# A change to a kernel

A Trainium2 kernel in raw Bass. Each change is traced through the code before it is run; then its result is given, and at the end why.

## The inputs

From the reference program:

~~~python
kernel_name = 'mk_decoder_postln_d1_seqx_r4_02fa18'
~~~

The reference program's inputs, by name, type and shape:

~~~text
x: float32 [32, 256, 256]
ctx_1024: float32 [32, 77, 256]
L0_attn_qkv_w: float32 [48, 256]
L0_attn_qkv_b: float32 [48]
L0_attn_proj_w: float32 [256, 256]
L0_attn_proj_b: float32 [256]
L0_ffn_bn_gamma: float32 [256]
L0_ffn_bn_beta: float32 [256]
L0_ffn_w_q: float32 [2048, 256]
L0_ffn_keys_p: float32 [8, 64, 2, 128]
L0_ffn_down: float32 [16384, 256]
L0_ffn_up: float32 [16384, 256]
~~~

## The kernel

This version passes the check below. Parts that the changes do not touch are left out, as marked.

~~~python
from contextlib import ExitStack
import concourse.bass as bass
from concourse import mybir
F32 = mybir.dt.float32
I32 = mybir.dt.int32
U32 = mybir.dt.uint32
ALU = mybir.AluOpType
ACT = mybir.ActivationFunctionType
AX = mybir.AxisListType
P = 128
BIG = 1e30
TINY = 1e-30
EPS = 1e-5
def decoder_layer(nc, x, xT, ctx_rows_d, ctx_cols_d, wqkvT_d, bqkv_d, projT_d, projb_d, gamma_d, beta_d, wq_d,
                  keysT_d, table_d, out_d):
    NB, S2, C = ctx_rows_d.shape
    T = x.shape[0] // NB
    NT = T // P
    CC = C // P
    HS = wqkvT_d.shape[1] // 3
    NHEAD = C // HS
# ... lines 22 to 26 left out
    NG = 4
    RG = (S2 + NG - 1) // NG
    RP = NG * RG
    W = T + 1
    assert NB == P // NG and C == T == 2 * P and W2 == 2 * C and NK == 64 and KD == P and NH == 8
    ctx = ExitStack()
    with ctx:
        def sb(name, shape, dt=F32):
            return ctx.enter_context(nc.sbuf_tensor(name, shape, dt))
        def sem(name):
# ... lines 37 to 43 stand in the diff
        GAP = 32
        gamma = sb("gamma", [P, CC])
        beta = sb("beta", [P, CC])
        keymap = sb("keymap", [P, CC, NPH * NK])
        bn_mv = sb("bn_mv", [P, CC, 2])
        bn_scale = sb("bn_scale", [P, CC])
        bn_shift = sb("bn_shift", [P, CC])
        bn_tmp = sb("bn_tmp", [P, CC])
        eps_col = sb("eps_col", [P, 1])
        x2_tile = sb("x2_tile", [P, 2, 2, C])
        DN = NK * NK // P * C
# ... lines 55 to 63 stand in the diff
        keymap_done = sem("keymap_done")
        x_in = [sem(f"x_in{i}") for i in range(2)]
        p_in = sem("p_in")
        xT_in = [sem(f"xT_in{i}") for i in range(2)]
        qkv_mm = sem("qkv_mm")
        qk_ready = sem("qk_ready")
        vT_ready = sem("vT_ready")
# ... lines 71 to 78 left out
        sum_done = sem("sum_done")
        var_ready = sem("var_ready")
        std_ready = sem("std_ready")
        x1_ready = sem("x1_ready")
        x1_out = [sem(f"x1_out{i}") for i in range(2)]
        x1T_mm = sem("x1T_mm")
        x1T_ready = sem("x1T_ready")
        ctxm2_ready = sem("ctxm2_ready")
        sq_ready = sem("sq_ready")
        dist_mm = sem("dist_mm")
# ... lines 89 to 95 stand in the diff
        entry_done = sem("entry_done")
        jumps_done = sem("jumps_done")
        path_done = sem("path_done")
        bounds_mm = sem("bounds_mm")
        bounds_ready = sem("bounds_ready")
        x1_in = [sem(f"x1_in{i}") for i in range(2)]
        mask_ready = sem("mask_ready")
# ... lines 103 to 145 left out
        ctx_rows = early.enter_context(nc.sbuf_tensor("ctx_rows", [S2, NB, C], F32))
        ctx_norm = early.enter_context(nc.sbuf_tensor("ctx_norm", [RP, NB], F32))
# ... lines 148 to 150 left out
        wqkv = early.enter_context(nc.sbuf_tensor("wqkv", [P, CC, 2 * GAP + HS], F32))
        bias = early.enter_context(nc.sbuf_tensor("bias", [2 * GAP + HS, 1], F32))
        proj = early.enter_context(nc.sbuf_tensor("proj", [P, C], F32))
        ones = early.enter_context(nc.sbuf_tensor("ones", [P, RP], F32))
        fold = early.enter_context(nc.sbuf_tensor("fold", [P, NB], F32))
        bn = early.enter_context(nc.sbuf_tensor("bn", [P, CC, NB, 6], F32))
        def loop(eng, start, end):
            return nc.Fori(start, end, engines=bass.OrderedEngineSet([eng.engine]), hint_back_edge=True)
        def rest(eng, spare):
            eng.sem_inc(spare, 1)
        def later(b, n):
            return not (isinstance(b, int) and b < n)
        def pipeline(eng, stages, peel, unroll=2, total=NB):
            def step(i, lane):
                for stage, lag, *lanes in stages:
                    if lag is None:
                        stage()
                        continue
                    b = i - lag
                    if not isinstance(b, int) or 0 <= b < total:
                        stage(b, (lane - lag) % (lanes[0] if lanes else 2))
            for i in range(peel):
                step(i, i)
            with loop(eng, 0, (total - peel) // unroll) as j:
                for u in range(unroll):
                    step(j * unroll + (peel + u), peel + u)
            for i in range(total, total + max(lag or 0 for _, lag, *_ in stages)):
                step(i, i)
        def dmas(b, par):
            return 8 * (b - par) + 16
        with ExitStack() as st:
# ... lines 182 to 188 stand in the diff
            qT = sa("qT", [P, 2, T])
            kT = sa("kT", [P, 2, T])
            vT = sa("vT", [P, 2, T])
            v_sb = sa("v_sb", [P, 2, NT, P])
            weiT = sa("weiT", [P, 2, 3, P])
            headT = sa("headT", [P, 2, T])
            y1 = sa("y1", [P, 2, NT, C])
            st1 = sa("st1", [P, 2, NT, 6])
            mv1 = sa("mv1", [P, 2, NT, 2])
            sd1 = sa("sd1", [P, 2, NT])
            rs1 = sa("rs1", [P, 2, NT])
            x1_sb = sa("x1_sb", [P, 2, NT, C])
            x1T = sa("x1T", [P, 2, CC, T])
# ... lines 202 to 208 stand in the diff
            ps_attn = bank[3][:, :].rearrange("p (t c) -> p t c", t=NT)
            ps_x1T = bank[4][:, :].rearrange("p (c t) -> p c t", c=CC)
            ps_dist = bank[5][0:RP, 0:T]
            block = st.enter_context(nc.Block())
            xb = x.rearrange("(b t p) c -> b p t c", b=NB, t=NT)
            x1b = x1_d.rearrange("(b t p) c -> b p t c", b=NB, t=NT)
            xTb = xT.rearrange("(k p) (b t) -> b p k t", k=CC, b=NB)
            @block.sync
            def _(sp):
# ... lines 218 to 235 stand in the diff
                def load_x(b, par):
                    if later(b, 2):
                        sp.wait_ge(sum_done, b - 1)
                    sp.dma_start(x_sb[:, par], one(xb, b)).then_inc(x_in[par], 16)
# ... lines 240 to 272 stand in the diff
                pool.drain()
                pool.affine_select(out=ident[:, :], in_=ident[:, :], compare_op=ALU.not_equal, fill=1.0, base=0,
                                   pattern=[[-1, P]], channel_multiplier=1)
                pool.affine_select(out=causal[:, :, :], in_=causal[:, :, :], compare_op=ALU.is_ge, fill=0.0,
                                   base=0, pattern=[[0, NT], [1, P]], channel_multiplier=-1)
                pool.drain()
                pool.nop().then_inc(consts, 1)
                def squares(b, par):
                    pool.wait_ge(x1T_ready, b + 1)
                    pool.tensor_tensor(x1sq[:, :, :], x1T[:, par], x1T[:, par], ALU.mult)
                    pool.drain()
                    if later(b, 2):
                        pool.wait_ge(dist_mm, b - 1)
                    pool.tensor_tensor(x1sum[:, par, :], x1sq[:, 0, :], x1sq[:, 1, :], ALU.add).then_inc(sq_ready, 1)
                    pool.drain()
                pipeline(pool, [(squares, 0)], 2)
            @block.tensor
            def _(pe):
                def qkv(b, par):
                    pe.wait_ge(xT_in[par], dmas(b, par))
                    if later(b, 1):
                        pe.wait_ge(vT_ready, b)
                    for c in range(CC):
                        mm = pe.matmul(ps_qkv, wqkv[:, c, :], xT_sb[:, par, c, :], start=(c == 0), stop=(c == CC - 1))
# ... lines 297 to 302 stand in the diff
                        mm = pe.transpose(ps_v[:, t, :], vT[:, par, t * P:(t + 1) * P], ident[:, :])
                    mm.then_inc(v_mm, 1)
                def wei(b, par):
                    pe.wait_ge(qk_ready, b + 1)
                    if later(b, 1):
                        pe.wait_ge(weio_ready, b)
                    pe.matmul(ps_wei[:, 0, :], kT[:, par, P:T], qT[:, par, P:T], start=True, stop=True)
                    pe.matmul(ps_wei[:, 1:3, :].rearrange("p k t -> p (k t)"), kT[:, par, 0:P], qT[:, par, :],
                              start=True, stop=True).then_inc(wei_mm, 1)
                def head(b, par):
                    pe.wait_ge(v_ready, b + 1)
                    pe.wait_ge(weid_ready, b + 1)
                    pe.wait_ge(weio_ready, b + 1)
                    if later(b, 1):
                        pe.wait_ge(head_ready, b)
                    pe.matmul(ps_head, v_sb[:, par, 0, :], weiT[:, par, 1:3, :].rearrange("p k t -> p (k t)"),
                              start=True, stop=False)
                    pe.matmul(ps_head[:, P:T], v_sb[:, par, 1, :], weiT[:, par, 0, :], start=False, stop=True)\
                        .then_inc(head_mm, 1)
# ... lines 322 to 328 stand in the diff
                        mm = pe.matmul(ps_attn[:, t, :], headT[:, par, t * P:(t + 1) * P], proj[:, :],
                                       start=True, stop=True)
                    mm.then_inc(attn_mm, 1)
                def turn_x1(b, par):
                    pe.wait_ge(x1_ready, b + 1)
                    if later(b, 1):
                        pe.wait_ge(x1T_ready, b)
                    for c in range(CC):
# ... lines 337 to 340 left out
                def dist(b, par):
                    pe.wait_ge(ctxm2_ready, b + 1)
                    pe.wait_ge(x1T_ready, b + 1)
                    if later(b, 1):
                        pe.wait_ge(dist_ready, b)
                    for c in range(CC):
# ... lines 347 to 364 stand in the diff
                        .then_inc(vT_ready, 1)
                def wei_off(b, par):
                    act.wait_ge(weid_ready, b + 1)
                    act.wait_ge(wei_mm, b + 1)
                    if later(b, 2):
                        act.wait_ge(head_mm, b - 1)
                    act.activation(weiT[:, par, 2, :], ps_wei[:, 2, :], ACT.Copy).then_inc(weio_ready, 1)
                def x1_cols(b, par):
                    act.wait_ge(x1T_mm, b + 1)
                    if later(b, 2):
                        act.wait_ge(dist_mm, b - 1)
# ... lines 376 to 389 stand in the diff
                    if later(b, 2):
                        act.wait_ge(attn_mm, b - 1)
                    act.activation(headT[0:HS, par, :], ps_head[0:HS], ACT.Copy).then_inc(head_ready, 1)
                def std(b, par):
                    act.wait_ge(var_ready, b + 1)
                    act.activation(sd1[:, par, :], mv1[:, par, :, 1], ACT.Sqrt, bias=eps_col[:, :])\
                        .then_inc(std_ready, 1)
# ... lines 397 to 405 stand in the diff
                    dve.wait_ge(v_mm, b + 1)
                    if later(b, 2):
                        dve.wait_ge(head_mm, b - 1)
                    dve.tensor_copy(v_sb[:, par, :, 0:HS], ps_v[:, :, 0:HS]).then_inc(v_ready, 1)
                def wei_diag(b, par):
                    dve.wait_ge(wei_mm, b + 1)
                    if later(b, 2):
                        dve.wait_ge(head_mm, b - 1)
                    dve.tensor_tensor(weiT[:, par, 0:2, :], ps_wei[:, 0:2, :], causal[:, :, :], ALU.mult)\
                        .then_inc(weid_ready, 1)
                def dist(b, par):
                    dve.wait_ge(dist_mm, b + 1)
                    if later(b, 2):
                        dve.wait_ge(dist_out[par], dmas(b, par) - 16)
                    dve.tensor_scalar(dist_sb[:, par, :], ps_dist, ctx_norm[:, bass.ds(b, 1)], TINY, ALU.add, ALU.max)\
                        .then_inc(dist_ready, 1)
                def residual(b, par):
                    dve.wait_ge(attn_mm, b + 1)
                    dve.wait_ge(x_in[par], dmas(b, par))
                    dve.tensor_tensor(y1[:, par], ps_attn, x_sb[:, par], ALU.add).then_inc(sum_done, 1)
                def recip(b, par):
                    dve.wait_ge(std_ready, b + 1)
                    dve.reciprocal(rs1[:, par, :], sd1[:, par, :])
                def settle():
                    dve.drain()
                def stats(b, par):
                    for t in range(NT):
                        dve.bn_stats(out=st1[:, par, t, :], in_=y1[:, par, t, :])
                def aggr(b, par):
# ... lines 435 to 437 left out
                def scale(b, par):
                    if later(b, 2):
                        dve.wait_ge(x1_out[par], dmas(b, par) - 16)
                        dve.wait_ge(x1T_mm, b - 1)
                    for t in range(NT):
                        last = dve.tensor_scalar(x1_sb[:, par, t, :], y1[:, par, t, :], mv1[:, par, t, 0:1],
# ... lines 444 to 470 stand in the diff
            entry = shared[:, 2 * RG * T:3 * RG * T]
            picked = sw("picked", [P, 2, T])
            path = sw("path", [P, RG + 1])
            steps = sw("steps", [P, T])
            lo_hi = sw("lo_hi", [P, 2, RP])
            bounds = sw("bounds", [RP, 2, NB])
            wq_rows = sw("wq_rows", [P, NPH, C])
            keysT = sw("keysT", [P, NPH, NK])
            below = sw("below", [S2, 2, T])
            mask = sw("mask", [S2, 2, T])
            x1_sb = sw("x1_again", [P, 2, NT, C])
# ... lines 482 to 486 left out
            x2_sb = sw("x2_sb", [P, 2, NT, C])
            ps_bounds = bank[0][0:RP, 0:2 * NB].rearrange("p (a b) -> p a b", a=2)
            ps_warp = [bank[i][:, :].rearrange("p (t c) -> p t c", t=NT) for i in (1, 2, 5, 6)]
            ps_x2T = [bank[3 + i][:, :].rearrange("p (c t) -> p c t", c=CC) for i in range(2)]
            ps_key = [bank[4 + i] for i in range(4)]
            x1b = x1_d.rearrange("(b t p) c -> b p t c", b=NB, t=NT)
            x2b = x2_d.rearrange("(b t p) c -> b p t c", b=NB, t=NT)
            acc3 = acc[:, :].rearrange("p (r w) -> p r w", w=W)
            best3 = best[:, :].rearrange("p (r t) -> p r t", t=T)
            left3 = is_left[:, :].rearrange("p (r t) -> p r t", t=T)
            entry3 = entry[:, :].rearrange("p (r t) -> p r t", t=T)
            SCALE = 2.0 * T
            MID, END = RG // 2, 3 * RG // 4
            ps_dn = [bank[5 + i][:, :].rearrange("p (k c e) -> p k c e", k=CC, c=2) for i in range(2)]
            by_parity = table_d[0:NK * NK].rearrange("(h j b) w -> b h j w", b=2, j=NK // 2)
# ... lines 502 to 510 stand in the diff
                    return ap[bass.ds(b, 1)].rearrange("a p t c -> (a p) t c")
                def load(b, par):
                    if later(b, 2):
                        sp.wait_ge(warp_mm, b - 1)
                    sp.dma_start(x1_sb[:, par], one(x1b, b)).then_inc(x1_in[par], 16)
                def store(b, par):
# ... lines 517 to 520 left out
                for i in range(4):
                    some = slice(8 * i, 8 * (i + 1))
                    for b in range(2):
                        sp.dma_start(dn[P // 2 * b:P // 2 * (b + 1), some, :], by_parity[b][:, some, 0:C])\
                            .then_inc(dn_in[i], 16)
                pipeline(sp, [(load, 0), (store, 3)], 6)
                for par in range(2):
                    sp.wait_ge(x2_out[par], 16 * NB // 2)
                for n in range(2):
                    sp.dma_start(x2_tile[:, n], x2_d[n * 2 * P:(n + 1) * 2 * P].rearrange("(a p) c -> p a c", a=2))\
                        .then_inc(x2_in[n], 16)
            @block.gpsimd
            def _(pool):
                pool.memset(acc3[:, :, 0:1], BIG)
                pool.memset(acc[0:NB, 1:W], BIG)
# ... lines 536 to 541 stand in the diff
                pool.drain()
                pool.memset(lo_hi[:, :, :], 0.0)
                pool.memset(path[:, :], 0.0)
                pool.drain()
                pool.nop().then_inc(table_init, 1)
                pool.wait_ge(entry_done, 1)
                pool.tensor_copy(best3[:, MID:END, 0:1], entry3[:, MID:END, 0:1])
                pool.tensor_tensor(best3[:, MID:END, 1:T], entry3[:, MID:END, 1:T], entry3[:, MID:END, 0:T - 1], ALU.subtract)
                pool.drain()
                pool.nop().then_inc(jumps_done, 1)
                pool.wait_ge(bounds_ready, 1)
                def masks(b, par):
                    if later(b, 2):
                        pool.wait_ge(warp_mm, b - 1)
                    pool.tensor_scalar(mask[:, par, :], iota[0:S2, :], bounds[0:S2, 0, b:b + 1], None, ALU.is_ge)
                    pool.tensor_scalar(below[:, par, :], iota[0:S2, :], bounds[0:S2, 1, b:b + 1], None, ALU.is_le)
                    pool.drain()
                    pool.tensor_tensor(mask[:, par, :], mask[:, par, :], below[:, par, :], ALU.mult).then_inc(mask_ready, 1)
                for b in range(NB):
                    masks(b, b % 2)
            @block.scalar
            def _(act):
                act.activation(steps[:, :], iota[:, :], ACT.Copy, scale=1.0 / SCALE).then_inc(steps_ready, 1)
# ... lines 565 to 572 left out
                act.activation(bounds[:, :, :], ps_bounds[:, :, :], ACT.Copy, scale=SCALE).then_inc(bounds_ready, 1)
                def std(b, par):
                    act.wait_ge(var2_ready, b + 1)
                    act.activation(sd2[:, par, :], mv2[:, par, :, 1], ACT.Sqrt, bias=eps_col[:, :])\
                        .then_inc(std2_ready, 1)
                def norm(b, lane):
                    par = lane % 2
                    act.wait_ge(shift2_ready, b + 1)
                    if later(b, 2):
                        act.wait_ge(x2_out[par], dmas(b, par) - 16)
                        act.wait_ge(x2T_mm, b - 1)
                    for t in range(NT):
                        last = act.activation(x2_sb[:, par, t, :], ps_warp[lane][:, t, :], ACT.Identity,
                                              scale=rs2[:, par, t:t + 1], bias=nb2[:, par, t:t + 1])
                    last.then_inc(x2_ready, 1)
                pipeline(act, [(norm, 4, 4), (std, 3)], 8, unroll=4)
                act.wait_ge(bnvar_ready, 1)
                act.activation(bn_tmp[:, :], bn_mv[:, :, 1], ACT.Sqrt, bias=eps_col[:, :]).then_inc(bnstd_ready, 1)
            @block.tensor
            def _(pe):
                pe.wait_ge(wq_in, 32)
                for c in range(CC):
# ... lines 595 to 599 left out
                for q in range(NK // 4):
# ... lines 601 to 604 left out
                    for k in range(CC):
# ... lines 606 to 612 left out
                def warp(b, lane):
                    par = lane % 2
                    pe.wait_ge(mask_ready, b + 1)
                    pe.wait_ge(x1_in[par], dmas(b, par))
                    if later(b, 4):
                        pe.wait_ge(x2_ready, b - 3)
                    for t in range(NT):
                        pe.matmul(ps_warp[lane][:, t, :], mask[:, par, t * P:(t + 1) * P],
                                  ctx_rows[:, bass.ds(b, 1), :].rearrange("s a c -> s (a c)"),
# ... lines 622 to 624 left out
                def turn(b, par):
# ... lines 626 to 628 left out
                    for c in range(CC):
                        for t in range(NT):
                            mm = pe.transpose(ps_x2T[par][:, c, t * P:(t + 1) * P],
                                              x2_sb[:, par, t, c * P:(c + 1) * P], ident[:, :])
                    mm.then_inc(x2T_mm, 1)
                pipeline(pe, [(turn, 4), (warp, 1, 4)], 8, unroll=4)
            @block.vector
            def _(dve):
                dve.wait_ge(table_init, 1)
# ... lines 638 to 644 stand in the diff
                    def row(w, t):
                        dve.tensor_tensor(best[q, bass.ds(t, T)], acc[q, bass.ds(w + 1, T)], acc[q, bass.ds(w, T)],
                                          ALU.min)
                        dve.drain()
                        dve.tensor_tensor_scan(acc[q, bass.ds(w + W + 1, T)], best[q, bass.ds(t, T)],
                                               cost[q, bass.ds(t, T)], BIG, ALU.min, ALU.add)
# ... lines 651 to 656 stand in the diff
                dve.drain()
                dve.scalar_tensor_tensor(out=best3, in0=entry3, scalar=-0.75 / SCALE,
                                         in1=steps[:, None, :].to_broadcast([P, RG, T]), op0=ALU.mult, op1=ALU.add)
                dve.drain()
                for lo, hi in ((MID, RG), (0, MID)):
                    rows = slice(lo * T, hi * T)
                    dve.tensor_tensor_scan(entry[:, rows], is_left[:, rows], best[:, rows], 0.0, ALU.add, ALU.min)
                    dve.drain()
                    dve.nop().then_inc(entry_done, 1)
                for lo, hi in ((END, RG), (0, MID)):
# ... lines 667 to 671 left out
                def climb(q, r, t, par):
                    dve.scalar_tensor_tensor(out=picked[q, par, :], in0=steps[q, :], scalar=path[q, bass.ds(r + 1, 1)],
                                             in1=best[q, bass.ds(t, T)], op0=ALU.is_le, op1=ALU.mult,
                                             accum_out=path[q, bass.ds(r, 1)])
                    dve.drain()
                for g in range(NG - 1, -1, -1):
                    q, rows = slice(NB * g, NB * (g + 1)), min(RG, S2 - RG * g)
                    if g == NG - 1:
                        dve.memset(path[q, rows:rows + 1], (T - 1) / SCALE)
                    else:
                        dve.tensor_copy(path[q, RG:RG + 1], path[NB * (g + 1):NB * (g + 2), 0:1])
                    dve.drain()
                    for r in range(rows - 1, -1, -1):
                        climb(q, r, r * T, r % 2)
                for g in range(NG):
                    q, rows = slice(NB * g, NB * (g + 1)), min(RG, S2 - RG * g)
                    for a in range(2):
                        dve.tensor_copy(lo_hi[q, a, RG * g:RG * g + rows], path[q, a:a + rows])
                dve.drain()
                dve.nop().then_inc(path_done, 1)
                def stats(b, lane):
# ... lines 693 to 696 left out
                def aggr(b, par):
                    dve.wait_ge(stats2_done, b + 1)
                    rest(dve, dve_rests)
# ... lines 700 to 702 left out
                def recip(b, par):
                    dve.wait_ge(std2_ready, b + 1)
                    dve.reciprocal(rs2[:, par, :], sd2[:, par, :]).then_inc(rs2_done, 1)
                def shift(b, par):
                    dve.wait_ge(rs2_done, b + 1)
                    rest(dve, dve_rests)
                    dve.scalar_tensor_tensor(out=nb2[:, par, :], in0=mv2[:, par, :, 0], scalar=-1.0,
                                             in1=rs2[:, par, :], op0=ALU.mult, op1=ALU.mult)\
                        .then_inc(shift2_ready, 1)
                def chan_stats(b, par):
                    dve.wait_ge(x2T_mm, b + 1)
                    for c in range(CC):
                        last = dve.bn_stats(out=bn[:, c, bass.ds(b, 1), :].rearrange("p a s -> p (a s)"),
                                            in_=ps_x2T[par][:, c, :])
                    last.then_inc(bn_done, 1)
                pipeline(dve, [(recip, 3), (stats, 2, 4), (shift, 3), (chan_stats, 5), (aggr, 2)], 8, unroll=4)
                dve.drain()
                for c in range(CC):
# ... lines 721 to 724 left out
                dve.drain()
                dve.tensor_tensor(bn_scale[:, :], bn_scale[:, :], gamma[:, :], ALU.mult)
                dve.drain()
                dve.tensor_tensor(bn_tmp[:, :], bn_mv[:, :, 0], bn_scale[:, :], ALU.mult)
                dve.drain()
                dve.tensor_tensor(bn_shift[:, :], beta[:, :], bn_tmp[:, :], ALU.subtract).then_inc(norm_ready, 1)
        early.close()
        with ExitStack() as st:
            def se(name, shape, dt=F32):
                return st.enter_context(nc.sbuf_tensor(name, shape, dt))
# ... lines 735 to 738 left out
            TQ = P // NQ
# ... lines 740 to 742 left out
            up = se("up", [P, NK, C])
            gelh = se("gelh", [P, NK, P])[:, :, :], shared[:, DN:].rearrange("p (l m) -> p l m", m=P)
            hot = se("hot", [P, SLOTS, 2, TQ, NK])
            x2T = se("x2T", [P, 2, CC, 2, P])
            xnT = se("xnT", [P, CC, 2, P])
# ... lines 748 to 761 left out
            yo = se("yo", [P, 2, C])
# ... lines 763 to 765 left out
            ps_xT = bank[7][:, :].rearrange("p (k n) -> p k n", k=CC)
# ... lines 767 to 770 left out
            ps_out = bank[7][:, 0:C], bank[2][:, 0:C]
# ... lines 772 to 783 left out
            def half(i):
                return slice(H2 * i, H2 * (i + 1))
            def scores_of(g, a):
                if isinstance(g, int) and g < 2 and g != a:
                    return ps_score01 if a else ps_score10
                return ps_score[0] if isinstance(g, int) and g == 1 else ps_score[a]
            def vals_of(g):
                return ps_vals0 if isinstance(g, int) and g == 0 else ps_vals
            def within(g, n):
                return not isinstance(g, int) or g + n < GROUPS
            block = st.enter_context(nc.Block())
            @block.sync
            def _(sp):
                def one(ap, g):
                    return ap[bass.ds(g, 1)].rearrange("g p a c -> (g p) a c")
# ... lines 799 to 808 left out
                for c in range(2):
                    sp.dma_start(up[half(c), :, :], rows_d[:, :, C:2 * C]).then_inc(up_in, 16)
# ... lines 811 to 821 left out
            def _(pool):
                def gated(g, par, q):
                    pool.wait_ge(hot_ready, g * NQ + (q + 1))
                    rest(pool, pool_rests)
                    lo = hot[:, q % SLOTS, 1]
                    pool.tensor_tensor(lo, lo, valsT[:, par, 2, TQ * q:TQ * (q + 1), None].to_broadcast([P, TQ, NK]),
                                       ALU.mult).then_inc(gated_ready, 1)
# ... lines 829 to 833 left out
            def _(pe):
                def turn(g, par):
# ... lines 836 to 839 left out
                    if isinstance(g, int) and g == 2:
# ... lines 841 to 843 left out
                    for k in range(CC):
# ... lines 845 to 848 left out
                def score(g, a):
# ... lines 850 to 855 left out
                    for p in range(2):
                        for k in range(CC):
                            mm = pe.matmul(scores_of(g, a)[p][:, :], xnT[:, k, a, :],
                                           keymap[:, k, p * NH * NK:(p + 1) * NH * NK],
                                           start=(k == 0), stop=(k == CC - 1))
                    mm.then_inc(score_mm, 1)
                def turn_vals(g):
                    pe.wait_ge(place_ready, 2 * (g + 1))
                    pe.wait_ge(gate_ready, 2 * (g + 1))
                    if isinstance(g, int) and g < 2:
# ... lines 866 to 873 left out
                def hidden(g, par, q):
# ... lines 875 to 879 left out
                    for i in range(LQ):
                        lo = LQ * q + i
                        for k in range(CC):
                            for c in range(2):
                                mm = pe.matmul(ps_h[q % 2][half(c), i, :], dnT[:, k, lo // 2, half(lo % 2)], x2T[:, par, k, c, :],
                                               start=(k == 0), stop=(k == CC - 1))
                    mm.then_inc(h_mm, 1)
                def coefs(g, n):
# ... lines 888 to 893 left out
                    rest(pe, pe_rests)
# ... lines 895 to 931 left out
                def first(g, par):
# ... lines 933 to 946 left out
                first(0, 0)
                second(0, 0)
                first(1, 1)
                with loop(pe, 0, GROUPS // 2 - 2) as j:
                    for par in range(2):
                        g = 2 * j + (1 + par)
                        second(g, 1 - par)
                        first(g + 1, par)
                for g in range(GROUPS - 3, GROUPS - 1):
                    second(g, g % 2)
                    first(g + 1, (g + 1) % 2)
                second(GROUPS - 1, 1)
            @block.scalar
            def _(act):
                def norm_in(g):
# ... lines 962 to 964 left out
                    rest(act, act_rests)
                    for k in range(CC):
                        last = act.activation(xnT[:, k, :, :].rearrange("p a t -> p (a t)"), ps_xT[:, k, :], ACT.Identity,
                                              scale=bn_scale[:, k:k + 1], bias=bn_shift[:, k:k + 1])
                    last.then_inc(xn_ready, 1)
                def raw_in(g, par):
                    if later(g, 2):
                        act.wait_ge(h_mm, NQ * (g - 1))
                    rest(act, act_rests)
                    act.activation(x2T[:, par].rearrange("p k c m -> p k m c"),
                                   ps_xT.rearrange("p k (m c) -> p k m c", c=2), ACT.Copy).then_inc(x2T_ready, 1)
                def gates(g, a):
# ... lines 977 to 979 left out
                    rest(act, act_rests)
                    act.activation(vals[:, 2, a, :], sel[:, :, :].rearrange("p h k -> p (h k)"), ACT.Sigmoid)\
                        .then_inc(gate_ready, 1)
                def vals_cols(g, par):
                    act.wait_ge(valsT_mm, g + 1)
                    rest(act, act_rests)
                    act.activation(valsT[:, par], vals_of(g), ACT.Copy).then_inc(valsT_ready, 1)
                def gelu(g, par, q):
                    act.wait_ge(h_mm, g * NQ + (q + 1))
                    rest(act, act_rests)
                    act.activation(gelh[par][:, LQ * q:LQ * (q + 1), :], ps_h[q % 2], ACT.Gelu).then_inc(gel_ready, 1)
                def std(g):
                    act.wait_ge(var3_ready, g + 1)
                    rest(act, act_rests)
                    act.activation(sd3[:, :], mv3[:, :, 1], ACT.Sqrt, bias=eps_col[:, :]).then_inc(std3_ready, 1)
# ... lines 995 to 1010 left out
                def step(g, par):
                    for q in range(NQ):
# ... lines 1013 to 1020 left out
                        if q == 3 and later(g, 1):
                            std(g - 1)
# ... lines 1023 to 1026 left out
                std(GROUPS - 1)
            @block.vector
            def _(dve):
                def route(g, a):
                    dve.wait_ge(score_mm, 2 * g + (a + 1))
                    rest(dve, dve_rests)
# ... lines 1033 to 1035 left out
                    dve.drain()
# ... lines 1037 to 1041 left out
                    dve.tensor_tensor(pair[:, :], top[:, 0, :, :, None].to_broadcast([P, NH, K, K]),
                                      top[:, 1, :, None, :].to_broadcast([P, NH, K, K]), ALU.add)
                    dve.drain()
                    if later(g, 1) or a:
                        dve.wait_ge(gate_ready, 2 * g + a)
                        rest(dve, dve_rests)
# ... lines 1048 to 1050 left out
                    dve.drain()
# ... lines 1052 to 1054 left out
                    dve.drain()
# ... lines 1056 to 1058 left out
                    dve.drain()
# ... lines 1060 to 1062 left out
                    dve.drain()
                    for p in range(2):
                        by_head = pick[p].rearrange("p (h k) j -> p h k j", h=NH)
                        dve.tensor_tensor(by_head, by_head, top_i[:, p, :, None, :].to_broadcast([P, NH, K, K]), ALU.mult)
                    dve.drain()
                    if later(g, 1):
                        dve.wait_ge(valsT_mm, g)
                        rest(dve, dve_rests)
                    for p in range(2):
                        last = dve.tensor_reduce(vals[:, p, a, :], pick[p], AX.X, ALU.add)
                    last.then_inc(place_ready, 1)
                    dve.drain()
                def hots(g, par, q):
# ... lines 1076 to 1079 left out
                    rest(dve, dve_rests)
# ... lines 1081 to 1083 left out
                def coefs(g, par, n):
# ... lines 1085 to 1087 left out
                    rest(dve, dve_rests)
                    for a in range(2):
                        some = gelh[par][:, :, H2 * a + TQ * n:H2 * a + TQ * (n + 1)]
                        last = dve.tensor_tensor(some, ps_a[a][:, :].rearrange("p (t l) -> p l t", l=NK), some, ALU.mult)
                    last.then_inc(coef_ready, 1)
                def norm(g):
                    dve.wait_ge(out_mm, g + 1)
                    dve.wait_ge(res_in, 16 * (g + 1))
                    for e in range(2):
                        last = dve.tensor_tensor(yo[:, e, :], ps_out[e], yo[:, e, :], ALU.add)
                    last.then_inc(sum3_done, 1)
                    dve.drain()
                    for e in range(2):
                        dve.bn_stats(out=st3[:, e, :], in_=yo[:, e, :])
                    dve.drain()
# ... lines 1103 to 1105 left out
                def scale(g):
                    dve.wait_ge(std3_ready, g + 1)
                    dve.reciprocal(rs3[:, :], sd3[:, :])
                    dve.drain()
                    for e in range(2):
                        last = dve.tensor_scalar(yo[:, e, :], yo[:, e, :], mv3[:, e, 0:1], rs3[:, e:e + 1],
                                                 ALU.subtract, ALU.mult)
# ... lines 1113 to 1119 left out
                def step(g, par):
                    for n in range(NA):
# ... lines 1122 to 1124 left out
                        if n == 3 and later(g, 1):
                            scale(g - 1)
# ... lines 1127 to 1136 left out
                scale(GROUPS - 1)
def kernel(x, ctx_1024, L0_attn_qkv_w, L0_attn_qkv_b, L0_attn_proj_w, L0_attn_proj_b, L0_ffn_bn_gamma,
# ... lines 1139 to 1143 left out
    B, T, C = x.shape
# ... lines 1145 to 1147 left out
    flat = x.reshape(B * T, C)
    kp = a(L0_ffn_keys_p)
    ins = {
        "x": flat,
        "xT": a(flat.T),
        "ctx_rows": ctx_1024,
        "ctx_cols": a(ctx_1024.transpose(2, 0, 1)),
        "wqkvT": a(a(L0_attn_qkv_w).T),
        "bqkv": a(L0_attn_qkv_b).reshape(3 * hs, 1),
        "projT": a(a(L0_attn_proj_w).reshape(C, C // hs, hs).transpose(2, 0, 1)).reshape(hs, C * (C // hs)),
        "projb": a(L0_attn_proj_b).reshape(1, C),
        "gamma": a(a(L0_ffn_bn_gamma).reshape(C // 128, 128).T),
        "beta": a(a(L0_ffn_bn_beta).reshape(C // 128, 128).T),
# ... lines 1161 to 1166 left out
    for name, v in ins.items():
        arrays[f"in_{name}"] = v
        args.append(nc.dram_tensor(f"in_{name}", v.shape, mybir.dt.from_np(v.dtype), kind="ExternalInput").ap())
    args.append(nc.dram_tensor("out_y", (B * T, C), mybir.dt.float32, kind="ExternalOutput").ap())
    decoder_layer(nc, *args)
    r = run(nc, [arrays], core_ids=[0])
    return r.results[0]["out_y"].reshape(B, T, C)
~~~

## The check

Each version is built for the chip and then run in the instruction-level simulator with its race detector on. The run must end, and the outputs must be finite and agree with the reference within bounds. A version can fail by a data race, a semaphore race, a deadlock, NaN or inf, wrong values, a read of memory that it has not written, or a refusal by the build. The simulator fills memory that was never written with NaN and refuses most reads of bytes that still belong to an earlier tile.

## Change 1, to the kernel above

~~~diff
--- before.py
+++ after.py
@@ -37,7 +37,6 @@
             return ctx.enter_context(nc.semaphore(name))
         x1_d = nc.dram_tensor("x1_scratch", (x.shape[0], C), F32, kind="Internal").ap()
         x2_d = nc.dram_tensor("x2_scratch", (x.shape[0], C), F32, kind="Internal").ap()
-        dist_d = nc.dram_tensor("dist_scratch", (NB, RP * T), F32, kind="Internal").ap()
         bank = [ctx.enter_context(nc.psum_tensor(f"bank{i}", [P, 512], F32)) for i in range(8)]
         ident = sb("ident", [P, P])
         places = sb("places", [P, NK])
@@ -55,9 +54,13 @@
         shared = sb("shared", [P, 2 * DN])
         dnT = shared[:, 0:DN].rearrange("p (k j e) -> p k j e", k=CC, e=P)
         dn = shared[:, DN:].rearrange("p (j c) -> p j c", c=C)
+        cost = shared[:, 0:RG * T]
         w_in = sem("w_in")
         wq_in = sem("wq_in")
-        ctx_in = [sem(f"ctx_in{i}") for i in range(NB // 8)]
+        rows_in = [sem(f"rows_in{i}") for i in range(2)]
+        cols_in = [sem(f"cols_in{i}") for i in range(2)]
+        norm_seen = sem("norm_seen")
+        pads = sem("pads")
         consts = sem("consts")
         setup_v = sem("setup_v")
         keymap_mm = sem("keymap_mm")
@@ -89,7 +92,6 @@
         dist_ready = sem("dist_ready")
         root_ready = sem("root_ready")
         dist_out = [sem(f"dist_out{i}") for i in range(2)]
-        cost_in = [sem(f"cost_in{g}") for g in range(NG)]
         table_init = sem("table_init")
         tables_done = sem("tables_done")
         steps_ready = sem("steps_ready")
@@ -182,7 +184,7 @@
             def sa(name, shape, dt=F32):
                 return st.enter_context(nc.sbuf_tensor(name, shape, dt))
             projT = sa("projT", [HS, C * NHEAD])
-            ctx_cols = sa("ctx_cols", [P, CC, NB, S2])
+            ctx_cols = sa("ctx_cols", [P, CC, 2, S2])
             ctxm2 = sa("ctxm2", [P, 2, CC, RP])
             x_sb = sa("x_sb", [P, 2, NT, C])
             xT_sb = sa("xT_sb", [P, 2, CC, T])
@@ -202,7 +204,7 @@
             x1sq = sa("x1sq", [P, CC, T])
             x1sum = sa("x1sum", [P, 2, T])
             dist_sb = sa("dist_sb", [RP, 2, T])
-            sq_scr = sa("sq_scr", [S2, 8, C])
+            sq_scr = sa("sq_scr", [S2, C])
             ps_qkv, ps_v = bank[0][0:2 * GAP + HS, 0:T], bank[6][:, 0:NT * P].rearrange("p (t d) -> p t d", t=NT)
             ps_wei = bank[1][:, 0:3 * P].rearrange("p (k t) -> p k t", k=3)
             ps_head = bank[2][:, 0:T]
@@ -218,18 +220,6 @@
                 def one(ap, b):
                     return ap[bass.ds(b, 1)].rearrange("a p t c -> (a p) t c")
                 def load_xT(b, par):
-                    if isinstance(b, int) and b == 1:
-                        sp.wait_ge(consts, 1)
-                        for dst, src in ((projT[:, :], projT_d), (proj[HS:HS + 1, :], projb_d),
-                                         (gamma[:, :], gamma_d), (beta[:, :], beta_d)):
-                            sp.dma_start(dst, src).then_inc(p_in, 16)
-                    if isinstance(b, int) and 2 <= b < 2 + NB // 8:
-                        some = slice(8 * (b - 2), 8 * (b - 1))
-                        sp.dma_start(ctx_rows[:, some, :], ctx_rows_d[some].rearrange("b s c -> s b c"))\
-                            .then_inc(ctx_in[b - 2], 16)
-                        sp.dma_start(ctx_cols[:, :, some, :],
-                                     ctx_cols_d[:, some].rearrange("(k p) b s -> p k b s", k=CC))\
-                            .then_inc(ctx_in[b - 2], 16)
                     if later(b, 2):
                         sp.wait_ge(qkv_mm, b - 1)
                     sp.dma_start(xT_sb[:, par], one(xTb, b)).then_inc(xT_in[par], 16)
@@ -240,33 +230,53 @@
                 def store_x1(b, par):
                     sp.wait_ge(x1_ready, b + 1)
                     sp.dma_start(one(x1b, b), x1_sb[:, par]).then_inc(x1_out[par], 16)
+                def load_ctx(b, par):
+                    if later(b, 2):
+                        sp.wait_ge(norm_seen, b - 1)
+                        sp.wait_ge(ctxm2_ready, b - 1)
+                    sp.dma_start(ctx_rows[:, b, :], ctx_rows_d[b]).then_inc(rows_in[par], 16)
+                    sp.dma_start(ctx_cols[:, :, par, :], ctx_cols_d[:, b].rearrange("(k p) s -> p k s", k=CC))\
+                        .then_inc(cols_in[par], 16)
                 def store_dist(b, par):
                     sp.wait_ge(root_ready, b + 1)
-                    sp.dma_start(dist_d[bass.ds(b, 1)].rearrange("a (i j) -> (a i) j", i=RP),
-                                 dist_sb[:, par]).then_inc(dist_out[par], 16)
+                    for g in range(NG):
+                        sp.dma_start(cost[NB * g + b:NB * g + b + 1, :].rearrange("a (r t) -> a r t", t=T),
+                                     dist_sb[RG * g:RG * (g + 1), par, :]).then_inc(dist_out[par], 16)
+                load_xT(0, 0)
                 for part in range(3):
                     of = slice(HS * part, HS * (part + 1))
                     at = slice(GAP * part, GAP * part + HS)
                     sp.dma_start(wqkv[:, :, at], wqkvT_d[:, of].rearrange("(k p) d -> p k d", k=CC)).then_inc(w_in, 16)
                     sp.dma_start(bias[at, :], bqkv_d[of]).then_inc(w_in, 16)
-                pipeline(sp, [(load_xT, 0), (load_x, 5), (store_x1, 7), (store_dist, 10)], 12)
+                load_xT(1, 1)
+                sp.wait_ge(pads, 1)
+                for dst, src in ((projT[:, :], projT_d), (proj[HS:HS + 1, :], projb_d),
+                                 (gamma[:, :], gamma_d), (beta[:, :], beta_d)):
+                    sp.dma_start(dst, src).then_inc(p_in, 16)
+                for i in range(1, NB + 6):
+                    for stage, lag, first in ((load_xT, 0, 2), (load_x, 1, 0), (load_ctx, 2, 0), (store_x1, 5, 0),
+                                              (store_dist, 6, 0)):
+                        if first <= i - lag < NB:
+                            stage(i - lag, (i - lag) % 2)
                 for par in range(2):
                     sp.wait_ge(x1_out[par], 16 * NB // 2)
-                    sp.wait_ge(dist_out[par], 16 * NB // 2)
+                    sp.wait_ge(dist_out[par], 16 * NG * NB // 2)
             @block.gpsimd
             def _(pool):
                 pool.memset(wqkv[:, :, HS:GAP], 0.0)
                 pool.memset(wqkv[:, :, GAP + HS:2 * GAP], 0.0)
+                pool.memset(proj[:, :], 0.0)
+                pool.memset(eps_col[:, :], EPS)
+                pool.drain()
+                pool.nop().then_inc(pads, 1)
                 pool.memset(ones[:, :], 1.0)
                 pool.memset(qT[:, :, :], 0.0)
                 pool.memset(kT[:, :, :], 0.0)
                 pool.memset(vT[:, :, :], 0.0)
                 pool.memset(v_sb[:, :, :, :], 0.0)
-                pool.memset(proj[:, :], 0.0)
                 pool.memset(headT[:, :, :], 1.0)
                 pool.memset(ctxm2[:, :, :, :], 0.0)
                 pool.memset(ctx_norm[:, :], 0.0)
-                pool.memset(eps_col[:, :], EPS)
                 pool.memset(ident[:, :], 0.0)
                 pool.memset(causal[:, :, :], 1.0)
                 pool.iota(iota_i[:, :], [[1, T]], base=0, channel_multiplier=0)
@@ -297,6 +307,8 @@
                     mm.then_inc(qkv_mm, 1)
                 def turn_v(b, par):
                     pe.wait_ge(vT_ready, b + 1)
+                    if not later(b, 1):
+                        pe.wait_ge(consts, 1)
                     if later(b, 1):
                         pe.wait_ge(v_ready, b)
                     for t in range(NT):
@@ -322,7 +334,7 @@
                 def attn(b, par):
                     pe.wait_ge(head_ready, b + 1)
                     if not later(b, 1):
-                        pe.wait_ge(setup_v, 1)
+                        pe.wait_ge(setup_v, 2)
                     if later(b, 1):
                         pe.wait_ge(sum_done, b)
                     for t in range(NT):
@@ -347,18 +359,19 @@
                         pe.matmul(ps_dist, ctxm2[:, par, c, :], x1T[:, par, c, :], start=(c == 0), stop=False)
                     pe.wait_ge(sq_ready, b + 1)
                     pe.matmul(ps_dist, ones[:, :], x1sum[:, par, :], start=False, stop=True).then_inc(dist_mm, 1)
-                pe.wait_ge(consts, 1)
+                pe.wait_ge(pads, 1)
                 pe.wait_ge(w_in, 16 * 6)
-                pipeline(pe, [(head, 2), (qkv, 0), (wei, 1), (turn_v, 1), (attn, 3), (turn_x1, 6), (dist, 7)], 10)
+                pipeline(pe, [(qkv, 0), (head, 1), (dist, 4), (wei, 0), (turn_v, 0), (attn, 1), (turn_x1, 2)], 6)
             @block.scalar
             def _(act):
-                def qkv(b, par):
+                def qk(b, par):
                     act.wait_ge(qkv_mm, b + 1)
                     if later(b, 2):
                         act.wait_ge(wei_mm, b - 1)
                     act.activation(qT[0:HS, par, :], ps_qkv[0:HS, :], ACT.Identity, bias=bias[0:HS, :])
                     act.activation(kT[0:HS, par, :], ps_qkv[GAP:GAP + HS, :], ACT.Identity, bias=bias[GAP:GAP + HS, :])\
                         .then_inc(qk_ready, 1)
+                def v(b, par):
                     if later(b, 2):
                         act.wait_ge(v_mm, b - 1)
                     act.activation(vT[0:HS, par, :], ps_qkv[2 * GAP:, :], ACT.Identity, bias=bias[2 * GAP:, :])\
@@ -376,14 +389,12 @@
                         act.wait_ge(sq_ready, b - 1)
                     act.activation(x1T[:, par], ps_x1T[:, :, :], ACT.Copy).then_inc(x1T_ready, 1)
                 def ctx_scale(b, par):
-                    if not later(b, 1):
-                        for part in ctx_in:
-                            act.wait_ge(part, 32)
+                    act.wait_ge(cols_in[par], dmas(b, par))
                     if later(b, 2):
                         act.wait_ge(dist_mm, b - 1)
                     rest(act, act_rests)
                     act.activation(ctxm2[:, par, :, 0:S2],
-                                   ctx_cols[:, :, bass.ds(b, 1), :].rearrange("p k a s -> p k (a s)"),
+                                   ctx_cols[:, :, par, :],
                                    ACT.Copy, scale=-2.0).then_inc(ctxm2_ready, 1)
                 def head(b, par):
                     act.wait_ge(head_mm, b + 1)
@@ -397,9 +408,11 @@
                 def root(b, par):
                     act.wait_ge(dist_ready, b + 1)
                     act.activation(dist_sb[:, par, :], dist_sb[:, par, :], ACT.Sqrt).then_inc(root_ready, 1)
+                act.wait_ge(pads, 1)
+                act.activation(sd1[:, 0, 0:1], eps_col[:, :], ACT.Sqrt)
                 act.wait_ge(consts, 1)
                 act.wait_ge(w_in, 16 * 6)
-                pipeline(act, [(root, 9), (head, 2), (qkv, 0), (wei_off, 1), (ctx_scale, 6), (x1_cols, 6), (std, 4)], 12)
+                pipeline(act, [(qk, 0), (std, 2), (v, 0), (head, 1), (wei_off, 0), (ctx_scale, 3), (root, 4), (x1_cols, 2)], 6)
             @block.vector
             def _(dve):
                 def v(b, par):
@@ -444,27 +457,27 @@
                                                  rs1[:, par, t:t + 1], ALU.subtract, ALU.mult)
                     last.then_inc(x1_ready, 1)
                 def norms(b, par):
-                    if isinstance(b, int) and b < NB // 8:
-                        dve.wait_ge(ctx_in[b], 32)
-                        for k in range(8 * b, 8 * b + 8):
-                            dve.tensor_tensor_reduce(out=sq_scr[:, k % 8, :], in0=ctx_rows[:, k, :],
-                                                     in1=ctx_rows[:, k, :], scale=1.0, scalar=0.0, op0=ALU.mult,
-                                                     op1=ALU.add, accum_out=ctx_norm[0:S2, k:k + 1])
+                    dve.wait_ge(rows_in[par], dmas(b, par))
+                    rest(dve, norm_seen)
+                    rows = ctx_rows[:, bass.ds(b, 1), :].rearrange("s a c -> s (a c)")
+                    dve.scalar_tensor_tensor(out=sq_scr[:, :], in0=rows, scalar=1.0, in1=rows, op0=ALU.mult, op1=ALU.mult,
+                                             accum_out=ctx_norm[0:S2, bass.ds(b, 1)])
                 def setup(b, par):
+                    if not later(b, 2):
+                        dve.wait_ge(p_in, 64)
+                        some = slice(P * b, P * (b + 1))
+                        dve.tensor_reduce(proj[0:HS, some], projT[:, :].rearrange("d (c h) -> d c h", h=NHEAD)[:, some],
+                                          AX.X, ALU.add).then_inc(setup_v, 1)
                     if not later(b, 1):
-                        dve.wait_ge(p_in, 64)
-                        dve.tensor_reduce(proj[0:HS, :], projT[:, :].rearrange("d (c h) -> d c h", h=NHEAD), AX.X,
-                                          ALU.add).then_inc(setup_v, 1)
                         dve.tensor_copy(iota[:, :], iota_i[:, :])
                         dve.tensor_copy(places[:, :], iota_i[:, 0:NK])
                         dve.tensor_reduce(fold[:, :], ident[:, :].rearrange("p (g b) -> p b g", g=NG), AX.X, ALU.add)
                 dve.wait_ge(consts, 1)
-                pipeline(dve, [(residual, 4), (recip, 5), (dist, 8), (wei_diag, 1), (v, 1), (setup, 1), (settle, None),
-                               (norms, 4), (stats, 4), (scale, 5), (settle, None), (aggr, 4)], 10)
+                pipeline(dve, [(recip, 2), (settle, None), (scale, 2), (dist, 4), (wei_diag, 0), (v, 0), (setup, 0),
+                               (residual, 1), (stats, 1), (norms, 3), (settle, None), (aggr, 1)], 6)
         with ExitStack() as st:
             def sw(name, shape, dt=F32):
                 return st.enter_context(nc.sbuf_tensor(name, shape, dt))
-            cost = shared[:, 0 * RG * T:1 * RG * T]
             acc = sw("acc", [P, (RG + 1) * W])
             best = sw("best", [P, RG * T])
             is_left = shared[:, 1 * RG * T:2 * RG * T]
@@ -502,9 +515,6 @@
             block = st.enter_context(nc.Block())
             @block.sync
             def _(sp):
-                for g in range(NG):
-                    sp.dma_start(cost[NB * g:NB * (g + 1), :], dist_d[:, RG * T * g:RG * T * (g + 1)])\
-                        .then_inc(cost_in[g], 16)
                 sp.dma_start(keysT[:, :, :], keysT_d).then_inc(wq_in, 16)
                 sp.dma_start(wq_rows[:, :, :], wq_d.rearrange("(g d) c -> d g c", g=NPH)).then_inc(wq_in, 16)
                 def one(ap, b):
@@ -536,6 +546,7 @@
                 pool.drain()
                 pool.memset(acc[0:NB, 0:1], 0.0)
                 pool.drain()
+                pool.nop().then_inc(table_init, 1)
                 short = S2 - RG * (NG - 1)
                 pool.memset(acc3[P - NB:P, short + 1:, 1:W], BIG)
                 pool.memset(best[P - NB:P, short * T:], BIG)
@@ -638,7 +649,6 @@
                 for g in range(NG):
                     q = slice(NB * g, NB * (g + 1))
                     rows = min(RG, S2 - RG * g)
-                    dve.wait_ge(cost_in[g], 16)
                     if g:
                         dve.tensor_copy(acc[q, 0:W], acc[NB * (g - 1):NB * g, RG * W:(RG + 1) * W])
                         dve.drain()
@@ -651,6 +661,7 @@
                         dve.drain()
                     for r in range(rows):
                         row(r * W, r * T)
+                dve.wait_ge(table_init, 2)
                 dve.tensor_tensor(left3, acc3[:, 1:, 0:T], best3, ALU.is_ge)
                 dve.tensor_tensor(entry3, acc3[:, 0:RG, 0:T], acc3[:, 0:RG, 1:W], ALU.is_le)
                 dve.wait_ge(steps_ready, 1)
~~~

### Trace

1. The hunks, in diff order.
 - `dist_d` (DRAM scratch) goes away. `cost` moves up to `shared[:, 0:RG * T]`. `rows_in`, `cols_in`, `norm_seen` and `pads` appear; `ctx_in` and `cost_in` go.
 - `ctx_cols` shrinks to two slots, `sq_scr` to one row per partition.
 - The sync queue: `load_xT` loses its constant loads; `load_ctx` is new; `store_dist` issues NG = 4 copies from `dist_sb` into `cost`; an unrolled loop replaces the pipeline.
 - GpSimd: `proj`, `eps_col` and the wqkv gaps are set first, then `pads`.
 - TensorE: `turn_v(0)` waits `consts`, `attn(0)` waits `setup_v` 2, lags change.
 - ScalarE: `qkv` splits into `qk` and `v`, an early Sqrt is added, `ctx_scale` waits `cols_in`, lags change.
 - VectorE: `norms` goes per batch, `setup` splits in two, lags change.
 - Second block: the cost loads and `cost_in` waits go; `table_init` is raised twice and waited at 2.

2. Startup. Does anything use a constant before it is written? The weight and projection DMAs fill disjoint bytes or wait: `sp.wait_ge(pads, 1)` precedes the copy into `proj[HS:HS + 1, :]`, after the memset of `proj`. The wqkv gap memsets cover columns the weight DMAs do not touch, and TensorE waits both `pads` and `w_in` 96. ScalarE's early Sqrt reads `eps_col` after `pads`, and writes `sd1`, which `std(0)` rewrites only behind its wait for `var_ready` 1; that comes from `aggr(0)`, behind `attn(0)`, which waits for ScalarE's `head_ready`. `ident` is read first by `turn_v(0)`, behind `consts`. `qT`/`kT` are covered because ScalarE waits `consts` before `qk(0)`. These close.

3. `setup`. With b = 0 and 1, each waits `p_in` 64 and reduces 128 columns of `proj`, giving `setup_v` 2 in VectorE steps 0 and 1. `setup(1)` stands before `residual(0)` in step 1, so `attn(0)`, which needs 2, is not held by its own consumer. No cycle.

4. The sync loop by hand. `for i in range(1, NB + 6)` with lags load_xT 0, load_x 1, load_ctx 2, store_x1 5, store_dist 6.
 - i = 2: load_xT(2), load_x(1), load_ctx(0).
 - i = 3: load_xT(3), load_x(2), load_ctx(1).
 - i = 4: load_xT(4), load_x(3), load_ctx(2); the last waits `norm_seen` 1 and `ctxm2_ready` 1.
 - i = 5: load_xT(5), load_x(4), load_ctx(3), store_x1(0). `load_ctx(3)` waits `norm_seen` >= 2 and `ctxm2_ready` >= 2.
 The queue runs in program order for its waits, so `store_x1(0)` is issued only after `load_ctx(3)` has passed its waits.

5. VectorE by hand with the new stage list: recip 2, settle, scale 2, dist 4, wei_diag 0, v 0, setup 0, residual 1, stats 1, norms 3, settle, aggr 1.
 - Step 2: recip(0), scale(0) with no slot wait (b < 2), wei_diag(2), v(2), residual(1), stats(1), aggr(1).
 - Step 3: recip(1), scale(1) without a slot wait, wei_diag(3), v(3), residual(2), stats(2), norms(0), aggr(2). `norm_seen` becomes 1 here.
 - Step 4: recip(2), then scale(2), and only later norms(1).
 Does `scale(2)` need anything from the sync queue? It has `if later(b, 2): dve.wait_ge(x1_out[par], dmas(b, par) - 16)`. For b = 2, par = 0 that is 8·2 + 16 − 16 = 16. The only increment of `x1_out[0]` is the completion of `store_x1`; the first 16 come from `store_x1(0)`.

6. Joining steps 4 and 5. `store_x1(0)` stands behind `load_ctx(3)`. `load_ctx(3)` needs `norm_seen` 2. The second increment is `rest(dve, norm_seen)` in `norms(1)`, in VectorE step 4, after `scale(2)`. `scale(2)` needs `store_x1(0)`. Could `norm_seen` be raised elsewhere? In the printed lines only `norms` raises it, once per batch, and it is a new name, so unchanged left-out code cannot name it. Could an earlier SP trip hold the store? i = 4 gives i − lag = −1 for `store_x1`, which `first <= i - lag` skips. Both sides are Python integers (sync is unrolled, VectorE peels 6), so `later` gives True for b = 2 and 3. The cycle holds.

7. Is the point reached? At i = 4, `load_ctx(2)` needs `norms(0)` (step 3, needs `rows_in[0]` from load_ctx(0) at i = 2) and `ctx_scale(0)` (ScalarE step 3, needs `cols_in[0]`). VectorE step 3 needs batches up to 3 of xT and up to 2 of x, issued by i = 3. So both queues arrive at the cycle. The second wait is caught as well: `ctx_scale(1)` in ScalarE step 4 follows `wei_off(4)`, which waits `weid_ready` 5 from `wei_diag(4)`, behind `scale(2)`.

8. `store_dist`, in brief. Each batch now adds 64 to `dist_out[par]`, while VectorE's unchanged `dist` waits `dmas(b, par) - 16`, which for b = 2 is 16. The Trainium skill says an intermediate count does not tell which bytes have been moved, so the overwrite of `dist_sb` would be under-guarded. That wait belongs to `dist(2)` in VectorE step 6, past the point where step 4 stops. The final drain wait was scaled by NG, this one was not.

9. `store_dist` shapes: the destination is one partition viewed as [1, RG, T], the source [RG, T]. Element counts agree; whether the builder wants equal ranks the Trainium skill does not say.

10. Second block: `table_init` goes 1 then 2 on one queue in order, and VectorE waits 1 then 2. `cost` is complete at the end of the first block through `16 * NG * NB // 2`. This closes.

11. Weighing. The cycle sync `load_ctx(3)` → VectorE `norms(1)` → `scale(2)` → sync `store_x1(0)` depends on queue order alone and holds on every schedule. The `dist_out` under-wait is real but lies two VectorE steps later. The run is expected to stop with sync and VectorE waiting for each other.

Verdict before the run: it deadlocks (chance of passing: 3 in 100).

### Result

The version failed with a data race.

~~~text
RaceCondition: Single-core race (core 0)
READ(y1) without proper synchronization with prior op WRITE(y1) which is DVE instruction #10, but this READ is only synchronized with DVE instructions through #9.
Prior Instruction I-1159 : DVE TensorTensor wait:S[x_in0]>=16 out=[dt.float32@y1_set:[[1024, 128], [1, 512]]] in=[dt.float32@bank3_set:[[512, 128], [1, 512]], dt.float32@x_sb_set:[[1024, 128], [1, 512]]] op=AluOpType.add  update:S[sum_done]++1
Current Instruction I-1160 : DVE BNStats out=[dt.float32@st1_set:[[24, 128], [1, 6]]] in=[dt.float32@y1_set:[[1024, 128], [1, 256]]] 
~~~

## Trying a fix

The message names VectorE twice: `residual(0)` writes `y1` as I-1159, instruction #10, and `bn_stats` in `stats(0)` reads it as I-1160, ordered only through #9. Previously a `settle` separated the stages; the new list puts `(residual, 1), (stats, 1)` together, and queue order does not make a read-after-write safe. A drain must stand between them; `sum_done` only signals the sync queue. The later `settle` must stay for `st1`, so one is added.

Two faults lie behind it. Trace steps 4 to 6 give a cycle: `store_x1(0)` stands behind `load_ctx(3)`; placing the store first cuts it. In step 8, four copies make each `dist_out` turn 64, but `dist(2)` waits for 16; the wait becomes `8 * NG * (b - par)`, which is 64.

~~~diff
--- before.py
+++ after.py
@@ -255,5 +255,5 @@
                     sp.dma_start(dst, src).then_inc(p_in, 16)
                 for i in range(1, NB + 6):
-                    for stage, lag, first in ((load_xT, 0, 2), (load_x, 1, 0), (load_ctx, 2, 0), (store_x1, 5, 0),
+                    for stage, lag, first in ((load_xT, 0, 2), (load_x, 1, 0), (store_x1, 5, 0), (load_ctx, 2, 0),
                                               (store_dist, 6, 0)):
                         if first <= i - lag < NB:
@@ -430,5 +430,5 @@
                     dve.wait_ge(dist_mm, b + 1)
                     if later(b, 2):
-                        dve.wait_ge(dist_out[par], dmas(b, par) - 16)
+                        dve.wait_ge(dist_out[par], 8 * NG * (b - par))
                     dve.tensor_scalar(dist_sb[:, par, :], ps_dist, ctx_norm[:, bass.ds(b, 1)], TINY, ALU.add, ALU.max)\
                         .then_inc(dist_ready, 1)
@@ -475,5 +475,5 @@
                 dve.wait_ge(consts, 1)
                 pipeline(dve, [(recip, 2), (settle, None), (scale, 2), (dist, 4), (wei_diag, 0), (v, 0), (setup, 0),
-                               (residual, 1), (stats, 1), (norms, 3), (settle, None), (aggr, 1)], 6)
+                               (residual, 1), (settle, None), (stats, 1), (norms, 3), (settle, None), (aggr, 1)], 6)
         with ExitStack() as st:
             def sw(name, shape, dt=F32):
~~~

The drain completes `y1` before `bn_stats`. At i = 5 `store_x1(0)` needs only `scale(0)` from VectorE step 2, so `scale(2)` and then `norms(1)` can run and release `load_ctx(3)`. The `dist_out` wait now counts all four copies, and later ones follow it through `root_ready`. The remaining risks are left-out uses of `shared` in the first block and the reshaped copies into `cost`, which this run had not reached. A pass is likely. Chance of passing: 80 in 100.

The patched version passed the check.

The pass confirms the three edits together; the patched version was not run on a chip. The added drain cures the race; the other two hunks do not touch `y1`. No run tested any of the three alone.

"`sum_done` only signals the sync queue" is false: TensorE's `attn` waits for it too. Nor must it be a drain: a wait on VectorE for `sum_done` at b + 1 in `stats` would order the read as well. "needs only `scale(0)`" omits the queue: `load_x(4)`, ahead of `store_x1(0)`, waits `sum_done` 3, from VectorE step 3. `norms(1)` raises only one of the two counts that `load_ctx(3)` waits for; `ctx_scale(1)` raises the other.

## Why change 1 failed

The Trainium skill's Vector engine page decides the case: program order does not make a same-engine read-after-write safe. Before the change, `(settle, None)` after `setup` drained the add.

Chip harm is unclear: that page measured stale tails directly after the writer, and says one intervening instruction removes them. Here the first read takes the leading 256 of 512 columns, and the second has the first in between (not run).

The trace in hindsight. Step 5 missed the race, though its listing and its semaphore counts are right. It listed "residual(1), stats(1), aggr(1)" and examined only semaphore waits, without asking what besides DVE program order carried `y1` from one stage to the next. Step 11 then ranked the deadlock first, though the race stands in VectorE step 1, before the step 4 cycle.

The cycle in steps 4 to 7 survives a recount, but no run shows it: the race stopped the only run that had it. The patched version lacks it, since `(store_x1, 5, 0)` now precedes `(load_ctx, 2, 0)`.

Step 8's under-wait also recounts: 16 against the 64 that one `store_dist` adds. The patched version waits for 64 at b = 2 and again at b = 3. No run shows this fault either.

To carry over. When a change reorders the stages of one engine's pipeline or moves its drains, list each producer and consumer pair of compute instructions on that engine and check, from the earliest step onward, that a drain still lies between them, or a wait that can pass only after the producer has completed. Do this before ranking a deadlock that only a later step can reach.
